# A change to a kernel

A Trainium2 kernel in Tile for eight cores. Each change is traced through the code before it is run; then its result is given, and at the end why.

## The inputs

From the reference program:

~~~python
kernel_name = 'mk_xattn_seq_d1_seqx_r2_ee4a18'
~~~

The reference program's inputs, by name, type and shape, before any split over the cores:

~~~text
x: bfloat16 [32, 512, 512]
ctx_1024: bfloat16 [32, 77, 512]
L0_xattn_norm_w: bfloat16 [512]
L0_xattn_Wq: bfloat16 [512, 512]
L0_xattn_Wkv: bfloat16 [1024, 512]
L0_xattn_Wo: bfloat16 [512, 512]
~~~

## The kernel

This version passes the check below.

~~~python
import numpy as np
import concourse.bass as bass
import concourse.tile as tile
from concourse import mybir
from concourse.libnrt import (
    PhysicalAddress,
    get_dma_mask_from_physical,
    logical_to_physical_core_id,
)
BF = mybir.dt.bfloat16
F32 = mybir.dt.float32
ALU = mybir.AluOpType
ACT = mybir.ActivationFunctionType
ET = mybir.EngineType
NB = 4
T = 512
D = 512
S = 77
H = 16
HD = 32
G = 4
SCALE = 1.0 / float(np.sqrt(HD))
EPS = 1e-6
def input_shard_spec():
    return {}
def _tables():
    half = HD // 2
    inv = 1.0 / 10000.0 ** (np.arange(half, dtype=np.float64) / half)
    freq = np.concatenate([inv, inv])
    fr = np.tile(freq, 4)
    c = np.arange(T)
    t = 4 * (c % 128) + c // 128
    ang = fr[:, None] * t[None, :]
    kk = np.arange(S)
    angk = fr[:, None] * kk[None, :]
    R = np.zeros((HD, HD))
    for d in range(half):
        R[d, d + half] = -1.0
        R[d + half, d] = 1.0
    Rb = np.kron(np.eye(4), R)
    cols = [
        np.eye(128),
        Rb.T,
        Rb,
        np.ones((128, 32)),
        np.cos(angk),
        np.sin(angk),
        np.cos(ang),
        np.sin(ang),
    ]
    return np.concatenate(cols, axis=1).astype(np.float32)
def kernel(tc: tile.TileContext, ins: dict, outs: list) -> None:
    nc = tc.nc
    x, ctx = ins["x"], ins["ctx_1024"]
    nw, wq, wkv, wo = (ins["L0_xattn_" + n] for n in ("norm_w", "Wq", "Wkv", "Wo"))
    out = outs[0]
    import ml_dtypes
    tab_np = _tables().astype(ml_dtypes.bfloat16)
    tab_d = nc.inline_tensor(tab_np, name="rope_tables")
    NT = tab_np.shape[1]
    pid = nc.sync.partition_id()
    from contextlib import ExitStack
    with ExitStack() as st:
        const = st.enter_context(tc.sbuf_pool(name="const", bufs=1))
        setup_cm = tc.sbuf_pool(name="setup", bufs=2)
        work = setup_cm.__enter__()
        ps_s = st.enter_context(tc.psum_pool(name="ps_s", bufs=1))
        ps = st.enter_context(tc.psum_pool(name="ps", bufs=4))
        recv = const.tile([128, 7, NB, 4 * D], BF, name="recv")
        tab = const.tile([128, NT], BF, name="tab")
        ident = tab[:, 0:128]
        RbT = tab[:, 128:256]
        Rb = tab[:, 256:384]
        ones = tab[:, 384:416]
        cosk = tab[:, 416 : 416 + S]
        sink = tab[:, 416 + S : 416 + 2 * S]
        o = 416 + 2 * S
        cosq = tab[:, o : o + T]
        sinq = tab[:, o + T : o + 2 * T]
        nc.scalar.preload_act_table_set("natural_log_exp_and_others")
        x_sb = const.tile([128, NB, 4, D], BF, name="x_sb")
        ctx_sb = work.tile([S, NB, D], BF, name="ctx_sb", bufs=1)
        nw_sb = const.tile([128, 4], BF, name="nw_sb")
        nc.scalar.dma_start(out=tab[:], in_=tab_d[:, :])
        nc.sync.dma_start(
            out=ctx_sb[:],
            in_=ctx[bass.ds(pid * NB, NB)].rearrange("b s d -> s b d"),
        )
        for b in range(NB):
            nc.sync.dma_start(
                out=x_sb[:, b],
                in_=x[bass.ds(pid * NB + b, 1)].rearrange("o (p j) d -> p (o j) d", j=4),
            )
        with nc.allow_non_contiguous_dma(reason="512 norm weights"):
            nc.scalar.dma_start(out=nw_sb[:], in_=nw.rearrange("(k p) -> p k", p=128))
        nwf = const.tile([128, 4], F32, name="nwf")
        nc.vector.tensor_copy(out=nwf[:], in_=nw_sb[:])
        wT = {}
        for nm, src in (("k", wkv[0:D, :]), ("q", wq), ("v", wkv[D : 2 * D, :]), ("o", wo)):
            raw = work.tile([128, 4, D], BF, name="wraw")
            nc.scalar.dma_start(out=raw[:], in_=src.rearrange("(n p) d -> p n d", p=128))
            w = const.tile([128, 4, D], BF, name="w" + nm)
            wT[nm] = w
            for k in range(4):
                pt = ps.tile([128, D], BF, name="mm")
                for n in range(4):
                    nc.tensor.transpose(pt[:, n * 128 : (n + 1) * 128], raw[:, n, k * 128 : (k + 1) * 128], ident)
                if nm == "q":
                    nc.vector.tensor_scalar(out=w[:, k, :], in0=pt[:], scalar1=nwf[:, k : k + 1], scalar2=None, op0=ALU.mult)
                elif k % 2:
                    nc.vector.tensor_copy(out=w[:, k, :], in_=pt[:])
                else:
                    nc.scalar.copy(out=w[:, k, :], in_=pt[:])
        ctxT = const.tile([128, 4, NB, S], BF, name="ctxT")
        for b in range(NB):
            pt = ps.tile([128, 4, 128], BF, name="mm")
            for k in range(4):
                nc.tensor.transpose(pt[:, k, 0:S], ctx_sb[:, b, k * 128 : (k + 1) * 128], ident[0:S, 0:S])
            nc.vector.tensor_copy(out=ctxT[:, :, b, :], in_=pt[:, :, 0:S])
        K1 = const.tile([128, G, NB, S], BF, name="K1")
        K2 = const.tile([128, G, NB, S], BF, name="K2")
        cb = cosk.unsqueeze(1).to_broadcast([128, NB, S])
        sb_ = sink.unsqueeze(1).to_broadcast([128, NB, S])
        for g in range(G):
            pk = ps.tile([128, NB, S], F32, name="mm")
            for k in range(4):
                nc.tensor.matmul(pk[:], lhsT=wT["k"][:, k, g * 128 : (g + 1) * 128], rhs=ctxT[:, k], start=k == 0, stop=k == 3)
            kb = work.tile([128, NB, S], BF, name="kb")
            nc.scalar.copy(out=kb[:], in_=pk[:])
            pr = ps.tile([128, NB, S], F32, name="mm")
            nc.tensor.matmul(pr[:], lhsT=RbT, rhs=kb[:], start=True, stop=True)
            t1 = work.tile([128, NB, S], BF, name="t1")
            t2 = work.tile([128, NB, S], BF, name="t2")
            nc.vector.tensor_tensor(out=t1[:], in0=kb[:], in1=cb, op=ALU.mult)
            nc.vector.tensor_tensor(out=t2[:], in0=pr[:], in1=sb_, op=ALU.mult)
            nc.vector.tensor_tensor(out=K1[:, g], in0=t1[:], in1=t2[:], op=ALU.add)
            p2 = ps.tile([128, NB, S], F32, name="mm")
            nc.tensor.matmul(p2[:], lhsT=Rb, rhs=K1[:, g], start=True, stop=True)
            nc.scalar.copy(out=K2[:, g], in_=p2[:])
        V = const.tile([S, NB, D], BF, name="V")
        for b in range(NB):
            pv = ps.tile([S, D], F32, name="mm")
            for k in range(4):
                nc.tensor.matmul(pv[:], lhsT=ctxT[:, k, b, :], rhs=wT["v"][:, k, :], start=k == 0, stop=k == 3)
            nc.vector.tensor_copy(out=V[:, b, :], in_=pv[:])
        ss = const.tile([128, NB, 4], F32, name="ss")
        rr = const.tile([128, NB, 4], F32, name="rr")
        mhalf = const.tile([128, 4], F32, name="mhalf")
        nc.gpsimd.memset(mhalf[:], -0.5)
        for b in range(NB):
            for j in range(4):
                junk = work.tile([128, D], BF, name="junk")
                nc.scalar.activation(out=junk[:], in_=x_sb[:, b, j, :], func=ACT.Square, accum_out=ss[:, b, j : j + 1])
            nc.gpsimd.tensor_scalar(out=rr[:, b, :], in0=ss[:, b, :], scalar1=1.0 / D, scalar2=EPS, op0=ALU.mult, op1=ALU.add)
            nc.gpsimd.tensor_tensor(out=rr[:, b, :], in0=rr[:, b, :], in1=mhalf[:], op=ALU.pow)
        setup_cm.__exit__(None, None, None)
        work = st.enter_context(tc.sbuf_pool(name="work", bufs=2, reuse_waits="tile"))
        with tc.collective(replica_groups=[list(range(8))], shared_outs=[recv[:]], sems=NB) as cc:
            for b in range(NB):
                xT = work.tile([128, 4, T], BF, name="xT")
                for j in range(4):
                    xn = work.tile([128, D], BF, name="xn")
                    nc.vector.tensor_scalar(out=xn[:], in0=x_sb[:, b, j, :], scalar1=rr[:, b, j : j + 1], scalar2=None, op0=ALU.mult)
                    pt = ps.tile([128, 4, 128], BF, name="mm")
                    for k in range(4):
                        nc.tensor.transpose(pt[:, k, :], xn[:, k * 128 : (k + 1) * 128], ident)
                    nc.vector.tensor_copy(out=xT[:, :, j * 128 : (j + 1) * 128], in_=pt[:])
                oT = work.tile([128, G, T], BF, name="oT")
                for g in range(G):
                    pq = ps.tile([128, T], F32, name="mm")
                    for k in range(4):
                        nc.tensor.matmul(pq[:], lhsT=wT["q"][:, k, g * 128 : (g + 1) * 128], rhs=xT[:, k, :], start=k == 0, stop=k == 3)
                    qb = work.tile([128, T], BF, name="qb")
                    nc.vector.tensor_copy(out=qb[:], in_=pq[:])
                    A = work.tile([128, T], BF, name="A")
                    B = work.tile([128, T], BF, name="B")
                    nc.vector.tensor_tensor(out=A[:], in0=qb[:], in1=cosq, op=ALU.mult)
                    nc.gpsimd.tensor_tensor(out=B[:], in0=qb[:], in1=sinq, op=ALU.mult)
                    sc = ps_s.tile([S, 4, T], F32, name="sc")
                    for h in range(4):
                        r = slice(32 * h, 32 * h + 32)
                        nc.tensor.matmul(sc[:, h, :], lhsT=K1[r, g, b, :], rhs=A[r, :], start=True, stop=False)
                    for h in range(4):
                        r = slice(32 * h, 32 * h + 32)
                        nc.tensor.matmul(sc[:, h, :], lhsT=K2[r, g, b, :], rhs=B[r, :], start=False, stop=True)
                    P = work.tile([S, 4, T], BF, name="P")
                    nc.scalar.activation(out=P[:], in_=sc[:], func=ACT.Exp, scale=SCALE)
                    den = ps.tile([128, T], F32, name="mm")
                    num = ps.tile([128, T], F32, name="mm")
                    for h in range(4):
                        r = slice(32 * h, 32 * h + 32)
                        nc.tensor.matmul(den[r, :], lhsT=ones[0:S, :], rhs=P[:, h, :], start=True, stop=True, tile_position=(0, 32 * h))
                    for h in range(4):
                        r = slice(32 * h, 32 * h + 32)
                        c0 = g * 128 + 32 * h
                        nc.tensor.matmul(num[r, :], lhsT=V[:, b, c0 : c0 + 32], rhs=P[:, h, :], start=True, stop=True, tile_position=(0, 32 * h))
                    lnd = work.tile([128, T], F32, name="lnd")
                    nc.scalar.activation(out=lnd[:], in_=den[:], func=ACT.Ln)
                    rden = work.tile([128, T], BF, name="rden")
                    nc.scalar.activation(out=rden[:], in_=lnd[:], func=ACT.Exp, scale=-1.0)
                    nc.vector.tensor_tensor(out=oT[:, g, :], in0=num[:], in1=rden[:], op=ALU.mult)
                y = work.tile([128, 4, D], BF, name="y")
                for j in range(4):
                    po = ps.tile([128, D], F32, name="mm")
                    for g in range(G):
                        nc.tensor.matmul(po[:], lhsT=oT[:, g, j * 128 : (j + 1) * 128], rhs=wT["o"][:, g, :], start=g == 0, stop=g == 3)
                    nc.vector.tensor_tensor(out=y[:, j, :], in0=po[:], in1=x_sb[:, b, j, :], op=ALU.add)
                for arm in tc.SwitchCoreId([ET.Pool, ET.SP], n=128):
                    rank = arm.logical % 8
                    base = arm.logical - rank
                    if rank:
                        dst = logical_to_physical_core_id(base, arm.node_id_4)
                        pa = PhysicalAddress.from_phys(dst, node_id=arm.node_id_4)
                        cc.remote_dma(
                            recv[:, rank - 1, b, :],
                            y[:].rearrange("p j d -> p (j d)"),
                            remote_sem=cc.sems[b],
                            pid=pa.pnc,
                            routing_id=pa.rid,
                            dma_engine_mask=get_dma_mask_from_physical(int(arm), dst),
                        )
                    else:
                        if b == 0:
                            cc.wait_entry_barrier(synchronizes=[recv[:]])
                        nc.sync.dma_start(
                            out=out[b].rearrange("(p j) d -> p (j d)", j=4),
                            in_=y[:].rearrange("p j d -> p (j d)"),
                        )
                        inc = 0
                        for r in range(1, 8):
                            src = logical_to_physical_core_id(base + r, arm.node_id_4)
                            inc += bin(get_dma_mask_from_physical(src, int(arm))).count("1")
                        cc.wait_inc(cc.sems[b], inc, acquire=[recv[:, :, b, :]])
                        for r in range(1, 8):
                            nc.sync.dma_start(
                                out=out[r * NB + b].rearrange("(p j) d -> p (j d)", j=4),
                                in_=recv[:, r - 1, b, :],
                            )
~~~

## The check

Each version is built for the chip and then run in the instruction-level simulator with its race detector on. The run must end, and the outputs must be finite and agree with the reference within bounds. A version can fail by a data race, a semaphore race, a deadlock, NaN or inf, wrong values, a read of memory that it has not written, or a refusal by the build. The simulator fills memory that was never written with NaN and refuses most reads of bytes that still belong to an earlier tile. Tile gives a tile its slot at its first write; tiles of one tag take their slots in the order in which the code first writes them, while other ready work may be reordered; a deadlock over slots is found when the kernel is built.

## Change 1, to the kernel above

~~~diff
--- before.py
+++ after.py
@@ -62,177 +62,289 @@
     from contextlib import ExitStack
     with ExitStack() as st:
         const = st.enter_context(tc.sbuf_pool(name="const", bufs=1))
-        setup_cm = tc.sbuf_pool(name="setup", bufs=2)
-        work = setup_cm.__enter__()
+        work = st.enter_context(tc.sbuf_pool(name="work", bufs=2))
         ps_s = st.enter_context(tc.psum_pool(name="ps_s", bufs=1))
-        ps = st.enter_context(tc.psum_pool(name="ps", bufs=4))
+        ps = st.enter_context(tc.psum_pool(name="ps", bufs=1))
         recv = const.tile([128, 7, NB, 4 * D], BF, name="recv")
         tab = const.tile([128, NT], BF, name="tab")
         ident = tab[:, 0:128]
         RbT = tab[:, 128:256]
-        Rb = tab[:, 256:384]
         ones = tab[:, 384:416]
         cosk = tab[:, 416 : 416 + S]
         sink = tab[:, 416 + S : 416 + 2 * S]
         o = 416 + 2 * S
         cosq = tab[:, o : o + T]
         sinq = tab[:, o + T : o + 2 * T]
-        nc.scalar.preload_act_table_set("natural_log_exp_and_others")
         x_sb = const.tile([128, NB, 4, D], BF, name="x_sb")
-        ctx_sb = work.tile([S, NB, D], BF, name="ctx_sb", bufs=1)
+        ctx_sb = work.tile([S, NB, D], BF, name="P")
         nw_sb = const.tile([128, 4], BF, name="nw_sb")
+        nwf = const.tile([128, 4], F32, name="nwf")
+        ss = const.tile([128, NB, 4], F32, name="ss")
+        rr = const.tile([128, NB, 4], F32, name="rr")
+        mhalf = const.tile([128, 4], F32, name="mhalf")
+        ctxT = const.tile([128, 4, NB, S], BF, name="ctxT")
+        K1 = const.tile([128, G, NB, S], BF, name="K1")
+        K2 = const.tile([128, G, NB, S], BF, name="K2")
+        V = const.tile([S, NB, D], BF, name="V")
+        wT = {n: const.tile([128, 4, D], BF, name="w" + n) for n in "kqvo"}
+        raw = {}
+        for nm, tag in (("k", "y"), ("q", "y"), ("v", "oT"), ("o", "oT")):
+            raw[nm] = work.tile([128, 4, D], BF, name=tag)
+        wsrc = {"k": wkv[0:D, :], "q": wq, "v": wkv[D : 2 * D, :], "o": wo}
+        def load_w(eng, nm):
+            eng.dma_start(out=raw[nm][:], in_=wsrc[nm].rearrange("(n p) d -> p n d", p=128))
+        def load_x(b):
+            nc.sync.dma_start(
+                out=x_sb[:, b],
+                in_=x[bass.ds(pid * NB + b, 1)].rearrange("o (p j) d -> p (o j) d", j=4),
+            )
         nc.scalar.dma_start(out=tab[:], in_=tab_d[:, :])
+        load_w(nc.scalar, "k")
+        load_w(nc.scalar, "q")
+        with nc.allow_non_contiguous_dma(reason="512 norm weights"):
+            nc.gpsimd.dma_start(out=nw_sb[:], in_=nw.rearrange("(k p) -> p k", p=128))
         nc.sync.dma_start(
             out=ctx_sb[:],
             in_=ctx[bass.ds(pid * NB, NB)].rearrange("b s d -> s b d"),
         )
-        for b in range(NB):
-            nc.sync.dma_start(
-                out=x_sb[:, b],
-                in_=x[bass.ds(pid * NB + b, 1)].rearrange("o (p j) d -> p (o j) d", j=4),
-            )
-        with nc.allow_non_contiguous_dma(reason="512 norm weights"):
-            nc.scalar.dma_start(out=nw_sb[:], in_=nw.rearrange("(k p) -> p k", p=128))
-        nwf = const.tile([128, 4], F32, name="nwf")
-        nc.vector.tensor_copy(out=nwf[:], in_=nw_sb[:])
-        wT = {}
-        for nm, src in (("k", wkv[0:D, :]), ("q", wq), ("v", wkv[D : 2 * D, :]), ("o", wo)):
-            raw = work.tile([128, 4, D], BF, name="wraw")
-            nc.scalar.dma_start(out=raw[:], in_=src.rearrange("(n p) d -> p n d", p=128))
-            w = const.tile([128, 4, D], BF, name="w" + nm)
-            wT[nm] = w
-            for k in range(4):
-                pt = ps.tile([128, D], BF, name="mm")
-                for n in range(4):
-                    nc.tensor.transpose(pt[:, n * 128 : (n + 1) * 128], raw[:, n, k * 128 : (k + 1) * 128], ident)
-                if nm == "q":
-                    nc.vector.tensor_scalar(out=w[:, k, :], in0=pt[:], scalar1=nwf[:, k : k + 1], scalar2=None, op0=ALU.mult)
-                elif k % 2:
-                    nc.vector.tensor_copy(out=w[:, k, :], in_=pt[:])
-                else:
-                    nc.scalar.copy(out=w[:, k, :], in_=pt[:])
-        ctxT = const.tile([128, 4, NB, S], BF, name="ctxT")
-        for b in range(NB):
-            pt = ps.tile([128, 4, 128], BF, name="mm")
-            for k in range(4):
-                nc.tensor.transpose(pt[:, k, 0:S], ctx_sb[:, b, k * 128 : (k + 1) * 128], ident[0:S, 0:S])
-            nc.vector.tensor_copy(out=ctxT[:, :, b, :], in_=pt[:, :, 0:S])
-        K1 = const.tile([128, G, NB, S], BF, name="K1")
-        K2 = const.tile([128, G, NB, S], BF, name="K2")
+        load_x(0)
+        load_w(nc.sync, "v")
+        load_w(nc.sync, "o")
+        for b in range(1, NB):
+            load_x(b)
         cb = cosk.unsqueeze(1).to_broadcast([128, NB, S])
         sb_ = sink.unsqueeze(1).to_broadcast([128, NB, S])
-        for g in range(G):
-            pk = ps.tile([128, NB, S], F32, name="mm")
+        rot = ["m0", "m1", "m2", "m3"]
+        cnt = [0]
+        lim = [4]
+        def bank(shape, dt):
+            t = ps.tile(shape, dt, name=rot[cnt[0] % lim[0]])
+            cnt[0] += 1
+            return t
+        def copy(eng, o_, i_):
+            if eng is nc.scalar:
+                eng.copy(out=o_, in_=i_)
+            else:
+                eng.tensor_copy(out=o_, in_=i_)
+        def w_trans(nm, k, eng):
+            pt = bank([128, D], BF)
+            for n in range(4):
+                nc.tensor.transpose(pt[:, n * 128 : (n + 1) * 128], raw[nm][:, n, k * 128 : (k + 1) * 128], ident)
+            if nm == "q":
+                if eng is nc.scalar:
+                    nc.scalar.activation(out=wT[nm][:, k, :], in_=pt[:], func=ACT.Copy, scale=nwf[:, k : k + 1])
+                else:
+                    nc.vector.tensor_scalar(out=wT[nm][:, k, :], in0=pt[:], scalar1=nwf[:, k : k + 1], scalar2=None, op0=ALU.mult)
+            else:
+                copy(eng, wT[nm][:, k, :], pt[:])
+        def ctx_trans(b, eng):
+            pt = bank([128, 4, 128], BF)
+            for k in range(4):
+                nc.tensor.transpose(pt[:, k, 0:S], ctx_sb[:, b, k * 128 : (k + 1) * 128], ident[0:S, 0:S])
+            copy(eng, ctxT[:, :, b, :], pt[:, :, 0:S])
+        def keys(g):
+            pk = bank([128, NB, S], F32)
             for k in range(4):
                 nc.tensor.matmul(pk[:], lhsT=wT["k"][:, k, g * 128 : (g + 1) * 128], rhs=ctxT[:, k], start=k == 0, stop=k == 3)
             kb = work.tile([128, NB, S], BF, name="kb")
             nc.scalar.copy(out=kb[:], in_=pk[:])
-            pr = ps.tile([128, NB, S], F32, name="mm")
+            pr = bank([128, NB, S], F32)
             nc.tensor.matmul(pr[:], lhsT=RbT, rhs=kb[:], start=True, stop=True)
+            rb = work.tile([128, NB, S], BF, name="rb")
+            nc.scalar.copy(out=rb[:], in_=pr[:])
             t1 = work.tile([128, NB, S], BF, name="t1")
             t2 = work.tile([128, NB, S], BF, name="t2")
-            nc.vector.tensor_tensor(out=t1[:], in0=kb[:], in1=cb, op=ALU.mult)
-            nc.vector.tensor_tensor(out=t2[:], in0=pr[:], in1=sb_, op=ALU.mult)
-            nc.vector.tensor_tensor(out=K1[:, g], in0=t1[:], in1=t2[:], op=ALU.add)
-            p2 = ps.tile([128, NB, S], F32, name="mm")
-            nc.tensor.matmul(p2[:], lhsT=Rb, rhs=K1[:, g], start=True, stop=True)
-            nc.scalar.copy(out=K2[:, g], in_=p2[:])
-        V = const.tile([S, NB, D], BF, name="V")
-        for b in range(NB):
-            pv = ps.tile([S, D], F32, name="mm")
+            mul, add, sub = ALU.mult, ALU.add, ALU.subtract
+            nc.vector.tensor_tensor(out=K1[:, g], in0=kb[:], in1=cb, op=mul)
+            nc.vector.tensor_tensor(out=t1[:], in0=rb[:], in1=sb_, op=mul)
+            nc.vector.tensor_tensor(out=K1[:, g], in0=K1[:, g], in1=t1[:], op=add)
+            nc.vector.tensor_tensor(out=K2[:, g], in0=kb[:], in1=sb_, op=mul)
+            nc.vector.tensor_tensor(out=t2[:], in0=rb[:], in1=cb, op=mul)
+            nc.vector.tensor_tensor(out=K2[:, g], in0=K2[:, g], in1=t2[:], op=sub)
+        def values(b, eng):
+            pv = bank([S, D], F32)
             for k in range(4):
                 nc.tensor.matmul(pv[:], lhsT=ctxT[:, k, b, :], rhs=wT["v"][:, k, :], start=k == 0, stop=k == 3)
-            nc.vector.tensor_copy(out=V[:, b, :], in_=pv[:])
-        ss = const.tile([128, NB, 4], F32, name="ss")
-        rr = const.tile([128, NB, 4], F32, name="rr")
-        mhalf = const.tile([128, 4], F32, name="mhalf")
-        nc.gpsimd.memset(mhalf[:], -0.5)
-        for b in range(NB):
-            for j in range(4):
-                junk = work.tile([128, D], BF, name="junk")
-                nc.scalar.activation(out=junk[:], in_=x_sb[:, b, j, :], func=ACT.Square, accum_out=ss[:, b, j : j + 1])
+            copy(eng, V[:, b, :], pv[:])
+        def square(b, j, eng):
+            if eng is nc.scalar:
+                junk = work.tile([128, D], BF, name="junkA", bufs=1)
+                eng.activation(out=junk[:], in_=x_sb[:, b, j, :], func=ACT.Square, accum_out=ss[:, b, j : j + 1])
+            else:
+                junk = work.tile([128, D], BF, name="junkV", bufs=1)
+                eng.scalar_tensor_tensor(out=junk[:], in0=x_sb[:, b, j, :], scalar=1.0, in1=x_sb[:, b, j, :], op0=ALU.mult, op1=ALU.mult, accum_out=ss[:, b, j : j + 1])
+        def rstat(b):
             nc.gpsimd.tensor_scalar(out=rr[:, b, :], in0=ss[:, b, :], scalar1=1.0 / D, scalar2=EPS, op0=ALU.mult, op1=ALU.add)
             nc.gpsimd.tensor_tensor(out=rr[:, b, :], in0=rr[:, b, :], in1=mhalf[:], op=ALU.pow)
-        setup_cm.__exit__(None, None, None)
-        work = st.enter_context(tc.sbuf_pool(name="work", bufs=2, reuse_waits="tile"))
-        with tc.collective(replica_groups=[list(range(8))], shared_outs=[recv[:]], sems=NB) as cc:
+        xT = {}
+        oT = {}
+        y = {}
+        AB = {}
+        SC = {}
+        PP = {}
+        DN = {}
+        RD = {}
+        def x_norm(b, j):
+            xn = work.tile([128, D], BF, name="xn")
+            nc.vector.tensor_scalar(out=xn[:], in0=x_sb[:, b, j, :], scalar1=rr[:, b, j : j + 1], scalar2=None, op0=ALU.mult)
+            return xn
+        def x_trans(b, j, eng):
+            if j == 0:
+                xT[b] = work.tile([128, 4, T], BF, name="xT")
+            xn = x_norm(b, j)
+            pt = bank([128, 4, 128], BF)
+            for k in range(4):
+                nc.tensor.transpose(pt[:, k, :], xn[:, k * 128 : (k + 1) * 128], ident)
+            copy(eng, xT[b][:, :, j * 128 : (j + 1) * 128], pt[:])
+        def q_proj(u):
+            b, g = divmod(u, G)
+            pq = bank([128, T], F32)
+            for k in range(4):
+                nc.tensor.matmul(pq[:], lhsT=wT["q"][:, k, g * 128 : (g + 1) * 128], rhs=xT[b][:, k, :], start=k == 0, stop=k == 3)
+            A = work.tile([128, T], BF, name="A")
+            B = work.tile([128, T], BF, name="B")
+            nc.vector.tensor_tensor(out=A[:], in0=pq[:], in1=cosq, op=ALU.mult)
+            nc.vector.tensor_tensor(out=B[:], in0=pq[:], in1=sinq, op=ALU.mult)
+            AB[u] = (A, B)
+        def scores(u):
+            b, g = divmod(u, G)
+            sc = ps_s.tile([S, 4, T], F32, name="sc")
+            for Kx, Q, first in ((K1, AB[u][0], True), (K2, AB[u][1], False)):
+                for h in range(4):
+                    r = slice(32 * h, 32 * h + 32)
+                    nc.tensor.matmul(sc[:, h, :], lhsT=Kx[r, g, b, :], rhs=Q[r, :], start=first, stop=not first)
+            P = work.tile([S, 4, T], BF, name="P")
+            nc.scalar.activation(out=P[:], in_=sc[:], func=ACT.Exp, scale=SCALE)
+            PP[u] = P
+        def dennum(u):
+            b, g = divmod(u, G)
+            P = PP.pop(u)
+            den = ps.tile([128, T], F32, name="m2")
+            num = ps.tile([128, T], F32, name="m3")
+            for h in range(4):
+                r = slice(32 * h, 32 * h + 32)
+                nc.tensor.matmul(den[r, :], lhsT=ones[0:S, :], rhs=P[:, h, :], start=True, stop=True, tile_position=(0, 32 * h))
+            for h in range(4):
+                r = slice(32 * h, 32 * h + 32)
+                c0 = g * 128 + 32 * h
+                nc.tensor.matmul(num[r, :], lhsT=V[:, b, c0 : c0 + 32], rhs=P[:, h, :], start=True, stop=True, tile_position=(0, 32 * h))
+            nc.scalar.activation(out=den[:], in_=den[:], func=ACT.Ln)
+            rden = work.tile([128, T], BF, name="rden")
+            nc.scalar.activation(out=rden[:], in_=den[:], func=ACT.Exp, scale=-1.0)
+            RD[u] = (num, rden)
+        def o_mult(u):
+            b, g = divmod(u, G)
+            if g == 0:
+                oT[b] = work.tile([128, G, T], BF, name="oT")
+            num, rden = RD.pop(u)
+            nc.vector.tensor_tensor(out=oT[b][:, g, :], in0=num[:], in1=rden[:], op=ALU.mult)
+        def w_out(b, j):
+            if j == 0:
+                y[b] = work.tile([128, 4, D], BF, name="y")
+            po = bank([128, D], F32)
+            for g in range(G):
+                nc.tensor.matmul(po[:], lhsT=oT[b][:, g, j * 128 : (j + 1) * 128], rhs=wT["o"][:, g, :], start=g == 0, stop=g == 3)
+            nc.vector.tensor_tensor(out=y[b][:, j, :], in0=po[:], in1=x_sb[:, b, j, :], op=ALU.add)
+        def ship(cc, b, p):
+            j0 = p * JP
+            f = slice(j0 * D, (j0 + JP) * D)
+            sem = cc.sems[b * (4 // JP) + p]
+            def dst_rows(bb):
+                return out[bb].rearrange("(p j) d -> p j d", j=4)[:, j0 : j0 + JP, :]
+            for arm in tc.SwitchCoreId([ET.Pool, ET.SP], n=128):
+                rank = arm.logical % 8
+                base = arm.logical - rank
+                if rank:
+                    dst = logical_to_physical_core_id(base, arm.node_id_4)
+                    pa = PhysicalAddress.from_phys(dst, node_id=arm.node_id_4)
+                    cc.remote_dma(
+                        recv[:, rank - 1, b, f],
+                        y[b][:, j0 : j0 + JP].rearrange("p j d -> p (j d)"),
+                        remote_sem=sem,
+                        pid=pa.pnc,
+                        routing_id=pa.rid,
+                        dma_engine_mask=get_dma_mask_from_physical(int(arm), dst),
+                    )
+                else:
+                    if b == 0 and p == 0:
+                        cc.wait_entry_barrier(synchronizes=[recv[:]])
+                    nc.sync.dma_start(out=dst_rows(b), in_=y[b][:, j0 : j0 + JP])
+                    inc = 0
+                    for r in range(1, 8):
+                        src = logical_to_physical_core_id(base + r, arm.node_id_4)
+                        inc += bin(get_dma_mask_from_physical(src, int(arm))).count("1")
+                    cc.wait_inc(sem, inc, acquire=[recv[:, :, b, f]])
+                    for r in range(1, 8):
+                        nc.sync.dma_start(
+                            out=dst_rows(r * NB + b),
+                            in_=recv[:, r - 1, b, f].rearrange("p (j d) -> p j d", j=JP),
+                        )
+        JP = 2
+        with tc.collective(replica_groups=[list(range(8))], shared_outs=[recv[:]], sems=NB * (4 // JP)) as cc, \
+                tc.manual_schedule(engines={ET.PE, ET.Activation, ET.DVE, ET.Pool}):
+            va, ac = nc.vector, nc.scalar
+            nc.gpsimd.memset(mhalf[:], -0.5)
+            nc.scalar.preload_act_table_set("natural_log_exp_and_others")
+            nc.vector.tensor_copy(out=nwf[:], in_=nw_sb[:])
+            for k in range(4):
+                w_trans("k", k, (va, ac)[k % 2])
             for b in range(NB):
-                xT = work.tile([128, 4, T], BF, name="xT")
+                ctx_trans(b, (va, ac)[b % 2])
+            for j in range(4):
+                square(0, j, (va, ac)[j % 2])
+            rstat(0)
+            keys(0)
+            for k in range(4):
+                w_trans("q", k, (va, ac)[k % 2])
+            for j in range(4):
+                x_trans(0, j, (va, ac)[j % 2])
+            q_proj(0)
+            lim[0] = 2
+            filler = {
+                0: [lambda k=k: w_trans("v", k, (va, ac)[k % 2]) for k in range(4)] + [lambda: keys(1), lambda: values(0, va)],
+                1: [lambda: keys(2)] + [lambda j=j: square(1, j, va) for j in range(2)],
+                2: [lambda: keys(3)] + [lambda j=j: square(1, j, va) for j in range(2, 4)] + [lambda: rstat(1)],
+                3: [lambda k=k: w_trans("o", k, (va, ac)[k % 2]) for k in range(4)] + [lambda: values(1, va)],
+                6: [lambda: values(2, va)],
+                10: [lambda: values(3, va)],
+            }
+            NU = NB * G
+            sq = {2: 2, 3: 2, 6: 3, 7: 3}
+            xs = {}
+            for b in range(1, NB):
                 for j in range(4):
-                    xn = work.tile([128, D], BF, name="xn")
-                    nc.vector.tensor_scalar(out=xn[:], in0=x_sb[:, b, j, :], scalar1=rr[:, b, j : j + 1], scalar2=None, op0=ALU.mult)
-                    pt = ps.tile([128, 4, 128], BF, name="mm")
-                    for k in range(4):
-                        nc.tensor.transpose(pt[:, k, :], xn[:, k * 128 : (k + 1) * 128], ident)
-                    nc.vector.tensor_copy(out=xT[:, :, j * 128 : (j + 1) * 128], in_=pt[:])
-                oT = work.tile([128, G, T], BF, name="oT")
-                for g in range(G):
-                    pq = ps.tile([128, T], F32, name="mm")
-                    for k in range(4):
-                        nc.tensor.matmul(pq[:], lhsT=wT["q"][:, k, g * 128 : (g + 1) * 128], rhs=xT[:, k, :], start=k == 0, stop=k == 3)
-                    qb = work.tile([128, T], BF, name="qb")
-                    nc.vector.tensor_copy(out=qb[:], in_=pq[:])
-                    A = work.tile([128, T], BF, name="A")
-                    B = work.tile([128, T], BF, name="B")
-                    nc.vector.tensor_tensor(out=A[:], in0=qb[:], in1=cosq, op=ALU.mult)
-                    nc.gpsimd.tensor_tensor(out=B[:], in0=qb[:], in1=sinq, op=ALU.mult)
-                    sc = ps_s.tile([S, 4, T], F32, name="sc")
-                    for h in range(4):
-                        r = slice(32 * h, 32 * h + 32)
-                        nc.tensor.matmul(sc[:, h, :], lhsT=K1[r, g, b, :], rhs=A[r, :], start=True, stop=False)
-                    for h in range(4):
-                        r = slice(32 * h, 32 * h + 32)
-                        nc.tensor.matmul(sc[:, h, :], lhsT=K2[r, g, b, :], rhs=B[r, :], start=False, stop=True)
-                    P = work.tile([S, 4, T], BF, name="P")
-                    nc.scalar.activation(out=P[:], in_=sc[:], func=ACT.Exp, scale=SCALE)
-                    den = ps.tile([128, T], F32, name="mm")
-                    num = ps.tile([128, T], F32, name="mm")
-                    for h in range(4):
-                        r = slice(32 * h, 32 * h + 32)
-                        nc.tensor.matmul(den[r, :], lhsT=ones[0:S, :], rhs=P[:, h, :], start=True, stop=True, tile_position=(0, 32 * h))
-                    for h in range(4):
-                        r = slice(32 * h, 32 * h + 32)
-                        c0 = g * 128 + 32 * h
-                        nc.tensor.matmul(num[r, :], lhsT=V[:, b, c0 : c0 + 32], rhs=P[:, h, :], start=True, stop=True, tile_position=(0, 32 * h))
-                    lnd = work.tile([128, T], F32, name="lnd")
-                    nc.scalar.activation(out=lnd[:], in_=den[:], func=ACT.Ln)
-                    rden = work.tile([128, T], BF, name="rden")
-                    nc.scalar.activation(out=rden[:], in_=lnd[:], func=ACT.Exp, scale=-1.0)
-                    nc.vector.tensor_tensor(out=oT[:, g, :], in0=num[:], in1=rden[:], op=ALU.mult)
-                y = work.tile([128, 4, D], BF, name="y")
-                for j in range(4):
-                    po = ps.tile([128, D], F32, name="mm")
-                    for g in range(G):
-                        nc.tensor.matmul(po[:], lhsT=oT[:, g, j * 128 : (j + 1) * 128], rhs=wT["o"][:, g, :], start=g == 0, stop=g == 3)
-                    nc.vector.tensor_tensor(out=y[:, j, :], in0=po[:], in1=x_sb[:, b, j, :], op=ALU.add)
-                for arm in tc.SwitchCoreId([ET.Pool, ET.SP], n=128):
-                    rank = arm.logical % 8
-                    base = arm.logical - rank
-                    if rank:
-                        dst = logical_to_physical_core_id(base, arm.node_id_4)
-                        pa = PhysicalAddress.from_phys(dst, node_id=arm.node_id_4)
-                        cc.remote_dma(
-                            recv[:, rank - 1, b, :],
-                            y[:].rearrange("p j d -> p (j d)"),
-                            remote_sem=cc.sems[b],
-                            pid=pa.pnc,
-                            routing_id=pa.rid,
-                            dma_engine_mask=get_dma_mask_from_physical(int(arm), dst),
-                        )
-                    else:
-                        if b == 0:
-                            cc.wait_entry_barrier(synchronizes=[recv[:]])
-                        nc.sync.dma_start(
-                            out=out[b].rearrange("(p j) d -> p (j d)", j=4),
-                            in_=y[:].rearrange("p j d -> p (j d)"),
-                        )
-                        inc = 0
-                        for r in range(1, 8):
-                            src = logical_to_physical_core_id(base + r, arm.node_id_4)
-                            inc += bin(get_dma_mask_from_physical(src, int(arm))).count("1")
-                        cc.wait_inc(cc.sems[b], inc, acquire=[recv[:, :, b, :]])
-                        for r in range(1, 8):
-                            nc.sync.dma_start(
-                                out=out[r * NB + b].rearrange("(p j) d -> p (j d)", j=4),
-                                in_=recv[:, r - 1, b, :],
-                            )
+                    xs.setdefault(4 * b - 4 + j if b > 1 else (2 if j < 2 else 3), []).append((b, j))
+            for s in range(NU + 5):
+                if s >= 2 and s - 2 < NU:
+                    o_mult(s - 2)
+                if s < NU:
+                    scores(s)
+                for b, j in xs.get(s, []):
+                    if s != 2 and s != 3 or b != 1:
+                        x_trans(b, j, va)
+                pre = [f for f in filler.get(s, [])]
+                if s in (0, 1, 2):
+                    for f in pre:
+                        f()
+                    pre = []
+                for b, j in xs.get(s, []):
+                    if b == 1:
+                        x_trans(b, j, va)
+                if s + 1 < NU:
+                    q_proj(s + 1)
+                if 1 <= s <= NU:
+                    dennum(s - 1)
+                for f in pre:
+                    f()
+                if s in sq:
+                    h = 0 if s % 4 == 2 else 2
+                    square(sq[s], h, ac)
+                    square(sq[s], h + 1, ac)
+                    if h:
+                        rstat(sq[s])
+                wj = s - 5
+                if 0 <= wj < 4 * NB:
+                    b, j = divmod(wj, 4)
+                    w_out(b, j)
+                    if j % JP == JP - 1:
+                        ship(cc, b, j // JP)
~~~

### Trace

1. Hunks, in order.
 - Pools: one `work` pool, bufs=2, without `reuse_waits="tile"`. `ps` has bufs=1, over tags m0..m3.
 - `ctx_sb` takes tag "P". The `raw` tiles take tags "y" (k, q) and "oT" (v, o). `Rb` is dropped.
 - Loads: the norm weights move to the Pool queue, v and o weights to SP.
 - Helpers: `bank` rotates m0..m3, then m0/m1. `keys` forms K2 from kb and rb. `square` gains a VectorE form. `q_proj` reads PSUM twice. `dennum` does Ln in place.
 - `ship` sends halves (JP=2) on 8 semaphores.
 - `manual_schedule` covers PE, ACT, DVE and Pool. A 21-trip loop skews the stages.

2. PSUM count. `sc` is [77, 4, 512] fp32, 8192 bytes, 4 banks, bufs=1. m0..m3 are one bank each: pk is 4*77*4 = 1232 bytes and pq is 2048. The total is exactly 8 banks, so it fits.

3. SBUF bytes per partition, as the old kernel was close too.
 - const: recv 114688, tab 1594*2 = 3188, x_sb 16384, ctxT+K1+K2 7392, V 4096, weights 16384, small tiles 168. Sum 162300.
 - work: P, y, oT, xT at 8192 each = 32768; kb, rb, t1, t2 at 1232 each = 4928; junkA+junkV 2048; xn 2048; A+B 4096; rden 2048. Sum 47936.
 - Total 210236. The Trainium skill's SBUF page gives about 208 KiB usable. The margin is about 2,600. Rounding the eight 616-byte tiles to 32-byte multiples adds 192, and the small tiles add little more. It fits.

4. Does the K2 algebra hold? The old p2 is Rb.T @ K1 = -R K1. With K1 = k cos + (Rk) sin, R² = -1, and frequencies equal for d and d+16, this gives k sin - (Rk) cos. The new lines compute `kb*sb_`, `rb*cb`, and `op=sub` with K2 first. Same quantity, while A and B now skip the qb rounding. The in-place adds read and write matching elements.

5. Producer before consumer, by trip.
 - Prologue: all k weights, all ctx, square(0), rstat(0), keys(0), q weights, xT[0], q_proj(0).
 - s=0: scores(0); v weights, keys(1), values(0); q_proj(1).
 - s=1: scores(1) has keys(1); keys(2), square(1,0..1); q_proj(2); dennum(0) has V[0].
 - s=2: o_mult(0); scores(2); keys(3), square(1,2..3), rstat(1), and only then x_trans(1,0..1), since the first loop skips b=1.
 - s=3: scores(3); x_trans(1,2..3) precedes q_proj(4). rstat(2) ends this trip.
 - x_trans(2,j) comes at s=4..7 and q_proj(8) at s=7, after it. rstat(3) is at s=7, and x_trans(3,j) at s=8..11, with q_proj(12) at s=11.
 - V[1], V[2], V[3] at s=3, 6, 10 precede dennum(4), (8), (12) at s=5, 9, 13.
 - wT["o"] at s=3 precedes w_out(0,0) at s=5, and o_mult(3) opens s=5.
 - Last: dennum(15) at s=16, o_mult(15) at s=17 before w_out(3,0), w_out(3,3) at s=20 = NU+4. Nothing reads an unwritten tile.

6. Can a slot wait point forward in an engine's fixed order?
 - sc(s) waits for Exp(s-1), traced one trip earlier.
 - m2, m3: den(u) at s=u+1 follows Ln and Exp of u-1 at s=u. num(u) follows o_mult(u-1), which opens the same trip. The prologue users of m2/m3 have their copies traced before s=0.
 - m0, m1: every `bank` call is followed by its readers inside the same helper, before the next call. In q_proj both DVE reads precede the next use.
 - P: ctx_sb first, P0 second. P1 reuses ctx_sb, last read in the prologue. P2 at s=2 follows dennum(0) at s=1.
 - A, B: q_proj(s+1) takes the slot of s-1, whose scores are past.
 - oT: oT[0] at s=2 replaces raw v, done at s=0. oT[1] at s=6 replaces raw o, done at s=3. oT[2] at s=10 replaces oT[0], done at s=8. oT[3] at s=14 replaces oT[1], done at s=12.
 - y: y[0], y[1] replace raw k, q at s=5, 9. y[2] at s=13 follows ship(0,1) at s=8. y[3] at s=17 follows ship(1,1) at s=12.
 - xT[2] at s=4 follows q_proj(3) at s=2; xT[3] at s=8 follows q_proj(7) at s=6. Every wait looks backward, so no cycle appears.

7. Operand legality. q_proj has one PSUM input and one SBUF input, within the PSUM page's one-PSUM-input rule. rden and Ln are on ScalarE, and the in-place Ln writes fp32 to PSUM, a 4-byte write. Pool's compute touches only rr, ss and mhalf, all SBUF. `scalar_tensor_tensor` has both inputs at partition 0 and an fp32 accumulator in ss. Its reduction being a sum is not printed, and the Trainium skill does not say; with in1 equal to in0, a sum is the intended reading. ACT Copy with a [128,1] scale is an ordinary pointer operand.

8. PSUM groups. Each sc head has its own bank, so its start=True clears no other head's group. den and num use four distinct quadrants of a bank per column tile, and cleared bits are per quadrant. Nothing accumulates across them. The bf16 transposes here do not accumulate.

9. Is the exchange still sound? Index `b*2+p` runs 0..7 and `sems=NB * (4 // JP)` is 8. Each semaphore gets one half from seven senders, and inc counts those same masks. `acquire=[recv[:, :, b, f]]` covers exactly the columns read next. f is 0:1024 or 1024:2048, and recv, y and out halves are all 128x1024. The barrier stays at the first ship.

10. Does a Pool wait block arithmetic in a ring? rstat(3) at s=7 follows ship(0,0) at s=6. On rank 0 it may sit behind that wait. Ranks 1..7 send without awaiting rank 0's data, only its readiness, and rank 0's wait for seven halves depends on their earlier trips. The senders progress, so the wait ends. w_out(0,2) writes y columns 2..3, while ship(0,0) reads 0..1, so no bytes are shared.

11. Removed: the setup pool's exit and `reuse_waits`. Reuse is now by tag, with Tile ordering each first write after the last access. How `manual_schedule` nests with `SwitchCoreId` is not shown and no verdict rests on it.

12. Weighing: no fault was found in order, space, algebra or counts. The riskiest new access is the shared m3 bank written by dennum(s-1), closed by `o_mult(s - 2)` standing first in the same trip. Remaining doubt lies in the VectorE accumulator and the tight SBUF sum. The forecast is a pass.

Verdict before the run: it passes the check (chance of passing: 79 in 100).

### Result

The version passed the check.

## Why change 1 passed

A near version deadlocked:

~~~text
concourse.bass_interp.DeadlockException: Deadlock detected!
Tile m0_570 (needed by I-571, InstMatmult from kernel.py::131) is waiting for a slot of tag 'm0' (without tag= or offset=, a tile's tag is its name) of pool 'ps' (bufs=1); all of that tag's slots are held by m0_540.
If the tiles on a line above must be live at the same time, raise bufs= for their tag or give some of them another tag.
Core 0, ins I-572, InstMatmult from kernel.py::131 deadlocked waiting for instruction I-571, InstMatmult from kernel.py::131 to start in instruction I-572
[cut]
~~~

From that version to this one:

~~~diff
--- before.py
+++ after.py
@@ -117,6 +117,7 @@
         rot = ["m0", "m1", "m2", "m3"]
         cnt = [0]
+        lim = [4]
         def bank(shape, dt):
-            t = ps.tile(shape, dt, name=rot[cnt[0] % 4])
+            t = ps.tile(shape, dt, name=rot[cnt[0] % lim[0]])
             cnt[0] += 1
             return t
@@ -219,6 +220,6 @@
             b, g = divmod(u, G)
             P = PP.pop(u)
-            den = bank([128, T], F32)
-            num = bank([128, T], F32)
+            den = ps.tile([128, T], F32, name="m2")
+            num = ps.tile([128, T], F32, name="m3")
             for h in range(4):
                 r = slice(32 * h, 32 * h + 32)
@@ -299,4 +300,5 @@
                 x_trans(0, j, (va, ac)[j % 2])
             q_proj(0)
+            lim[0] = 2
             filler = {
                 0: [lambda k=k: w_trans("v", k, (va, ac)[k % 2]) for k in range(4)] + [lambda: keys(1), lambda: values(0, va)],
@@ -308,9 +310,9 @@
             }
             NU = NB * G
-            sq = {4: 2, 5: 2, 8: 3, 9: 3}
+            sq = {2: 2, 3: 2, 6: 3, 7: 3}
             xs = {}
             for b in range(1, NB):
                 for j in range(4):
-                    xs.setdefault(max(4 * (b - 1) - 1 + j, 0) if b > 1 else (2 if j < 2 else 3), []).append((b, j))
+                    xs.setdefault(4 * b - 4 + j if b > 1 else (2 if j < 2 else 3), []).append((b, j))
             for s in range(NU + 5):
                 if s >= 2 and s - 2 < NU:
@@ -336,5 +338,5 @@
                     f()
                 if s in sq:
-                    h = 0 if s % 4 == 0 else 2
+                    h = 0 if s % 4 == 2 else 2
                     square(sq[s], h, ac)
                     square(sq[s], h + 1, ac)
~~~

The likeliest break was the life of `num`. `dennum(u)` writes it in trip u+1, but its last reader is `o_mult(u)`, first in trip u+2, so every later bank call of trip u+1 falls inside that life.

The near version drew `num` from the four-bank rotation. By its counter, 19 calls precede the loop, and `num` of `dennum(2)` is call 44, so m0. In trip 3, `w_trans("o", 0..2)` then take m1, m2 and m3, and `w_trans("o", 3)` is call 48, m0 again. Its transposes wait for `o_mult(2)` on DVE. On DVE the copy of `values(1, va)` stands earlier, and its matmuls stand behind those transposes on PE. That closes the cycle. The message names the slot and PE instructions but not the DVE copy; that link is read from the order of the calls in the code. The id gap agrees: 540 plus eight matmuls, two activations, `rden` and three six-id `w_trans` leads to tile 570 and I-571.

Now `name="m3"` gives `num` a bank that `lim[0] = 2` keeps other calls off, and the next m3 write, in `dennum(3)`, follows `o_mult(2)`. The rule is in the message: with bufs=1 a tag's next tile waits for its holder's release. The fixed engine order comes from `manual_schedule`.

On a chip. No chip run of this version is shown, and a pass in the simulator leaves that open.

The trace in hindsight. The forecast was right. Step 6 decided it: m3 is rewritten only after `o_mult(u-1)`, "which opens the same trip", and m0/m1 tiles are read inside their own helper.

Step 10 is false in "On rank 0 it may sit behind that wait", where the wait for seven halves is meant: by default `cc.wait_inc` executes nothing and holds no engine. It is also false in "w_out(0,2) writes y columns 2..3": that call writes only j=2, and `w_out(0,3)` writes j=3.

The SBUF sum of 210236 recounts exactly. The pass settles the space doubt and the VectorE accumulator within the simulator. Step 11 rested on Tile's slot handling under `manual_schedule`, of which only the slot wait in the message is printed.

To carry over. When a kernel fixes engine order and skews stages over single-slot PSUM tags, list the bank calls between each tile's write and its last read in a later trip, and check that none takes its tag.
